# A change to a kernel

A Trainium2 kernel in raw Bass. Each change is traced through the code before it is run; then its result is given, and at the end why.

## The inputs

The reference program's inputs, by name, type and shape:

~~~text
L0_attn_h: float32 [2, 2048, 256]
L0_attn_gamma: float32 [256]
L0_attn_beta: float32 [256]
L0_attn_Wq: float32 [256, 1024]
L0_attn_bq: float32 [1024]
L0_attn_Wk: float32 [256, 1024]
L0_attn_bk: float32 [1024]
L0_attn_Wv: float32 [256, 1024]
L0_attn_bv: float32 [1024]
L0_attn_Wo: float32 [1024, 256]
L0_attn_bo: float32 [256]
L0_ffn_w_gate: int32 [768, 256]
L0_ffn_w_up: int32 [768, 256]
L0_ffn_w_down: int32 [256, 768]
~~~

## The kernel

This version passes the check below. Parts that the changes do not touch are left out, as marked.

~~~python
from contextlib import ExitStack
import concourse.bass as bass
from concourse import mybir
ALU = mybir.AluOpType
ACT = mybir.ActivationFunctionType
AX = mybir.AxisListType
F32 = mybir.dt.float32
F32R = mybir.dt.float32r
BF16 = mybir.dt.bfloat16
I32 = mybir.dt.int32
P = 128
BATCH, SEQ, DM = 2, 2048, 256
HEADS, DK = 16, 64
HALF = DK // 2
HID = 768
PAIRS = HEADS // 2
TT = SEQ // P
KC = DM // P
MC = HID // P
QK = 2 * P
TG = 4
GROUPS = TT // TG
NB = 512
BLOCKS = SEQ // NB
OC = HEADS * DK // P
SCALE = DK ** -0.5
DEQ = 1.0 / 127.0
EPS = 1e-5
MASKED = -1e30
UNITS = [(b, j, max(0, j - 4 * b) * P) for b in range(BLOCKS) for j in range(4 * b + 4)]
NU = len(UNITS)
MUNITS = [(t, c, min(NB, (t + 1) * P - c * NB)) for t in range(TT) for c in range(t // 4 + 1)]
NM = len(MUNITS)
GU = 2
NG = NU // GU
AHEAD = 18
SLOTS = 5
CHUNKS = BATCH * GROUPS
HALF_TILES = TG // 2
TURNS = GROUPS * KC
EARLY = 4
STAT_TILES = [(TG * g, TG * (g + 1)) for g in range(GROUPS)] + [(TT, 2 * TT)]
def units_to(b):
    return sum(4 * a + 4 for a in range(b))
XUSE = {0: "R3", 1: "M1", 2: "R0", 3: "Q0", 4: "K0", 5: "M2", 6: "R1", 7: "Q1", 8: "K1", 9: "V0", 10: "Q2", 11: "M3",
        12: "R2", 13: "K2", 14: "V1", 15: "Q3", 16: "V2", 17: "K3", 18: "V3", 19: "M0"}
SUMMED = {g: int(x[1]) for g, x in XUSE.items() if x[0] == "R"}
TURN_M = {g: int(x[1]) for g, x in XUSE.items() if x[0] == "M"}
PIECE = {g: (int(x[1]), "QK".index(x[0])) for g, x in XUSE.items() if x[0] in "QK"}
V_GROUPS = [g for g, x in XUSE.items() if x[0] == "V"]
BACK_PLACES = {6: [(9, 0), (10, 1), (11, 1), (13, 1), (14, 0), (15, 1), (16, 0), (18, 0)],
               7: [(3, 1), (5, 1), (8, 1), (9, 0), (11, 1), (14, 0), (16, 0), (18, 0)]}
V_PIECES = {it: {} for it in range(2 * PAIRS)}
for it in range(4):
    V_PIECES[it] = {(g, 0): (TT + 4 * it + i, 4 * it + i) for i, g in enumerate(V_GROUPS)}
    V_PIECES[PAIRS + it] = {(g, 0): (3 * TT + 4 * it + i, 4 * it + i) for i, g in enumerate(V_GROUPS)}
for it, places in BACK_PLACES.items():
    V_PIECES[it] = {place: (2 * TT + 8 * (it - 6) + i, 8 * (it - 6) + i) for i, place in enumerate(places)}
WV_LOAD = {(0, 2): 2, (0, 5): 3, (5, 3): 4, (5, 6): 5, (8, 2): 6, (8, 5): 7}
WV_SPLIT = {(0, 4): 2, (0, 7): 3, (5, 5): 4, (5, 8): 5, (8, 4): 6, (8, 7): 7}
def v_stored_for(it, chunk):
    return 0 if it < 4 else TT * (it // 4 - 1) + 4 * (chunk + 1)
EVICTED = {(g + 1) % NG: blk for g, blk in SUMMED.items()}
M_COUNT = [1 if g in (1, 5, 11, 19) else 3 if g in (3, 8, 13, 15) else 2 for g in range(NG)]
PROLOGUE_MAXIMA = 12
FIRST_COUNT = [2, 2, 2, 3, 3, 2, 2, 3, 3, 3, 3]
BLOCK_ENDS = [(units_to(b + 1) - 1) // GU for b in range(BLOCKS)]
HN_SPLIT = {(6, 7): 0, (6, 11): 1, (6, 16): 2, (7, 1): 3}
HN_LOAD = {(6, 5): 0, (6, 9): 1, (6, 14): 2, (6, 18): 3}
FFN_SPLIT = {5: 0, 7: 1, 9: 2, 11: 3}
OUT_SPLIT = {g: range(g - 12, g - 11) for g in range(12, 20)}
def postln_block_kernel(nc, h, gamma, beta, wqkv, bqk, bv, wo, bo, wgate_t, wup_t, wdown_t,
                        cos, sin, ident, masks, attn, hn_far, v_far, out):
    h, out = h.rearrange("b s d -> (b s) d"), out.rearrange("b s d -> (b s) d")
    with ExitStack() as ctx:
        def sb(name, shape, dt):
            return ctx.enter_context(nc.sbuf_tensor(name, shape, dt))
        def sem(name):
            return ctx.enter_context(nc.semaphore(name))
        with nc.sbuf_tensor("o_first_hi", [P, OC * NB], F32R) as o_first_hi:
# ... lines 81 to 87 left out
        ones_f = sb("ones_f", [P, DK], F32)
# ... lines 89 to 108 left out
        with ExitStack() as ctx_attn:
            def sba(name, shape, dt):
                return ctx_attn.enter_context(nc.sbuf_tensor(name, shape, dt))
            with nc.sbuf_tensor("hn_place", [P, 2, KC, SEQ], F32) as hn_place:
# ... lines 113 to 125 left out
            with nc.sbuf_tensor("qk1_place", [P, 2, KC, SEQ], F32) as qk1_place:
# ... lines 127 to 137 left out
        def split_sb(name, n):
            t = sb(name, [P, 2, n], F32R)
            return [t[:, 0, :], t[:, 1, :]]
# ... lines 141 to 145 left out
        with nc.sbuf_tensor("o_first_lo", [P, OC * NB], F32R) as o_first_lo:
# ... lines 147 to 163 left out
        with ExitStack() as ctx_ps:
            s_ps = ctx_ps.enter_context(nc.psum_tensor("s_ps", [P, 4, NB], F32))
            m_ps = ctx_ps.enter_context(nc.psum_tensor("m_ps", [P, 2, NB], F32))
            o_ps = ctx_ps.enter_context(nc.psum_tensor("o_ps", [P, NB], F32))
            x_ps = ctx_ps.enter_context(nc.psum_tensor("x_ps", [P, NB], F32))
# ... lines 169 to 171 left out
        gu_ps = ctx.enter_context(nc.psum_tensor("gu_ps", [P, 4, 512], F32))
        y_ps = ctx.enter_context(nc.psum_tensor("y_ps", [P, TG * DM], F32))[:, :]
        z_ps = ctx.enter_context(nc.psum_tensor("z_ps", [P, TG * DM], F32))[:, :]
# ... lines 175 to 218 left out
        scored = sem("scored")
        exped = sem("exped")
        summed = sem("summed")
        pv_done = sem("pv_done")
        o_out = sem("o_out")
# ... lines 224 to 259 left out
        FIRST, MIDDLE, SWITCH, LAST = "first", "middle", "switch", "last"
        def each_pair(engine, pair):
            kinds = {0: FIRST, PAIRS - 1: SWITCH, 2 * PAIRS - 1: LAST}
            for it in range(2 * PAIRS):
                pair(kinds.get(it, MIDDLE), it, it % 2, it % PAIRS, it // PAIRS)
        FINAL = 2 * PAIRS - 1
        def group_units(g):
            return range(GU * g, GU * g + GU)
        def group_maxima(kind, g):
            ns = range(AHEAD + sum(M_COUNT[:g]), AHEAD + sum(M_COUNT[:g + 1]))
            if kind is FIRST and ns[-1] < NM:
                return range(PROLOGUE_MAXIMA + sum(FIRST_COUNT[:g]), PROLOGUE_MAXIMA + sum(FIRST_COUNT[:g + 1]))
            return ns if kind is not LAST or ns[-1] < NM else []
        block = ctx.enter_context(nc.Block())
        @block.sync
        def _(sp):
            def load_input(batch, g):
                r0 = batch * SEQ + g * TG * P
                sp.dma_start(h_all[batch][:, TG * g:TG * (g + 1), :],
                             h[r0:r0 + TG * P, :].rearrange("(t p) d -> p t d", p=P))\
                  .then_inc(h_in[batch * GROUPS + g], 16)
            def load_w(cols):
                for j in range(2):
                    sp.dma_start(w_raw[:, :, j, :],
                                 wqkv[j, :, bass.ds(cols, P)].rearrange("(k p) n -> p k n", p=P)).then_inc(w_in, 16)
            def load_b(pr, par):
                sp.dma_start(b_qk[:, par, :], bqk[pr:pr + 1, :, :].rearrange("a p j -> p (a j)")).then_inc(b_in, 16)
            def load_wv(n, dst):
                four, k = n // KC % 2, n % KC
                sp.dma_start(dst, wqkv[2, k * P:(k + 1) * P, four * NB:(four + 1) * NB]).then_inc(wv_in, 16)
            def load_v(it, c0, c1, done):
                here, cols = slice(TG * c0, TG * c1), slice(it % 4 * P, (it % 4 + 1) * P)
                sp.dma_start(v[it % 2][:, here, :], v_far[it // 4, here, :, cols].rearrange("t p n -> p t n"))\
                  .then_inc(done, 16)
            def store_v(it, place):
                if place in V_PIECES[it]:
                    n, t = V_PIECES[it][place]
                    sp.wait_ge(v_done, n + 1)
                    sp.dma_start(v_far[n // TT, t, :, :], v_part[:, :]).then_inc(v_stored, 16)
            def load_ffn(dst, src, k, done):
                sp.dma_start(dst.rearrange("p (k n) -> p k n", k=k),
                             src.rearrange("(k p) n -> p k n", p=P)).then_inc(done, 16)
            def load_o(rows):
                sp.dma_start(o_raw[:, :, :], attn[:, bass.ds(rows, NB)].rearrange("(k p) n -> p k n", p=P))\
                  .then_inc(o_in, 16)
            def load_h(rows):
                sp.dma_start(h_g.rearrange("p (t d) -> p t d", t=TG),
                             h[bass.ds(rows, TG * P), :].rearrange("(t p) d -> p t d", p=P)).then_inc(hg_in, 16)
            def store_out(rows):
                sp.dma_start(out[bass.ds(rows, TG * P), :].rearrange("(t p) d -> p t d", p=P),
                             out_g.rearrange("p (t d) -> p t d", t=TG)).then_inc(out_stored, 16)
            def swap_halves(n, c, a):
                done = ((n * BLOCKS + c) * 2 + (a + 1))
                sp.wait_ge(qk_raw, done)
                for p in range(0, P, HALF):
                    q = p + HALF if p % DK == 0 else p - HALF
                    sp.dma_start(rot[p:p + HALF, a, :], qr[q:q + HALF, a, :]).then_inc(rot_in[a][c % 2], 16)
            def store_attn(it, head_rows, batch, blk):
                done = (it * BLOCKS + (blk + 2))
                sp.wait_ge(normed, done)
                n0 = batch * SEQ + blk * NB
                sp.dma_start(attn[bass.ds(head_rows, P), n0:n0 + NB], o_sum[:, :]).then_inc(o_stored, 16)
            def pair(kind, it, par, pr, batch):
                rows = (pr * P)
                for g in range(NG):
# ... lines 325 to 331 left out
                    if g == 2 and kind is not LAST:
                        coming = 1 if kind is SWITCH else pr + 2
                        split, coming, cols = (it + 2), (coming), (coming * P)
                        sp.wait_ge(w_lo, split)
# ... lines 336 to 351 left out
                    if g == 1 and kind is not FIRST:
                        turn = isinstance(pr, int) and pr == 0
                        store_attn(it - 1, (PAIRS - 1) * P if turn else (pr * P - P), batch - turn, BLOCKS - 1)
                    if g == 1 and kind is not LAST:
                        sp.wait_ge(pv_done, max(it * NG, 1))
# ... lines 357 to 409 left out
            each_pair(sp, pair)
            sp.wait_ge(scored, 2 * PAIRS * NU)
            load_h(0)
            store_attn(FINAL, (PAIRS - 1) * P, 1, BLOCKS - 1)
# ... lines 414 to 429 left out
            for t in range(0, TG, HALF_TILES):
                sp.wait_ge(tile_done, CHUNKS + 1 + t // HALF_TILES)
                r0 = (CHUNKS - 1) * NB + t * P
                sp.dma_start(out[r0:r0 + HALF_TILES * P, :].rearrange("(t p) d -> p t d", p=P),
                             out_g[:, t * DM:(t + HALF_TILES) * DM].rearrange("p (t d) -> p t d", t=HALF_TILES))\
                  .then_inc(out_stored, 16)
            sp.wait_ge(w_in, 32 * (BATCH * PAIRS + 1))
            sp.wait_ge(b_in, 16 * (BATCH * PAIRS + 1))
            sp.wait_ge(out_stored, 16 * (CHUNKS + 1) + 16)
        @block.gpsimd
        def _(pool):
            pool.wait_ge(primed, 1)
            def rest_wv(n, raw):
                pool.wait_ge(wv_hi, n + 1)
                nc.gpsimd.tensor_tensor(wv_hl[:, 1, n, :], raw, wv_hl[:, 0, n, :].bitcast(F32),
                                        ALU.subtract).then_inc(wv_lo, 1)
            def rest(i):
                g, k = i // KC, i % KC
                pool.wait_ge(a_hi, i + 1)
                nc.gpsimd.tensor_tensor(hn[:, 1, k, 512 * g:512 * (g + 1)], hn_f[i % 2],
                                        hn[:, 0, k, 512 * g:512 * (g + 1)].bitcast(F32), ALU.subtract)\
                  .then_inc(a_lo, 1)
            def remainders(c):
                here = slice(NB * c, NB * (c + 1))
                for a in range(2):
                    pool.wait_ge(qk_hi, 2 * c + a + 1)
                    nc.gpsimd.tensor_tensor(qk0[:, 2 + a, here], qc[:, c % 2, a, :], qk0[:, a, here].bitcast(F32),
                                            ALU.subtract).then_inc(qk_lo, 1)
            def pair(kind, it, par, pr, batch):
                for u in range(NU):
                    blk, j, q0 = UNITS[u]
                    if j == 0 and blk > 0:
                        continue
                    pool.wait_ge(exped, it * NU + (u + 1))
                    if j <= 1 and (kind is not FIRST or blk >= 2):
                        pool.wait_ge(r_done, it * BLOCKS + (blk - 1))
                    for a in range(2):
                        sums = acc[:, blk % 2, a, q0:NB]
                        probs = pt[:, u % SLOTS, a, q0:NB]
                        if j == 0:
                            last = nc.gpsimd.tensor_tensor(acc[:, 0, a, 0:P], probs[:, 0:P],
                                                           ones_f[:, 0:1].broadcast_to([P, P]), ALU.mult)
                            if a == 1:
                                last.then_inc(summed, 1)
                        elif j == 1:
                            last = nc.gpsimd.tensor_tensor(sums, pt[:, (u - 1) % SLOTS, a, q0:NB], probs, ALU.add)
                            if a == 1:
                                last.then_inc(summed, 4 if blk > 0 else 3)
                        else:
                            pool.wait_ge(summed, it * (2 * NU) + (2 * u + a - 1))
                            nc.gpsimd.tensor_tensor(sums, sums, probs, ALU.add).then_inc(summed, 1)
            rest(0)
            rest(1)
            rest_wv(0, wv_raw[:, :])
            rest_wv(1, v_part[:, :])
            for i in range(2, TURNS):
                rest(i)
            for c in range(BLOCKS):
                remainders(c)
            each_pair(pool, pair)
        @block.scalar
        def _(act):
            act.wait_ge(primed, 1)
            def root_input(n):
                t0, t1 = STAT_TILES[n]
                act.wait_ge(a_eps, n + 1)
                nc.scalar.activation(std[:, t0:t1], mv[:, t0:t1, 1], ACT.Sqrt).then_inc(a_std, 1)
            def weights(n, first=False):
                act.wait_ge(w_in, n * 32 + 32)
                if not first:
                    act.wait_ge(qk_proj, n * (2 * BLOCKS))
                nc.scalar.activation(w_hl[:, 0, :, :], w_raw[:, :, :, :].rearrange("p k j n -> p k (j n)"), ACT.Copy)\
                  .then_inc(w_hi, 1)
            def piece_hi(n, c, a, par):
                act.wait_ge(roped, n * (2 * BLOCKS) + (2 * c + a + 1))
                nc.scalar.activation(qk[par][:, a, NB * c:NB * (c + 1)], qc[:, c % 2, a, :], ACT.Copy)\
                  .then_inc(qk_hi, 1)
            def shifts(n, blk):
                act.wait_ge(m_turned, n * BLOCKS + (blk + 1))
                nc.scalar.activation(aux[:, :], x_ps[:, :], ACT.Copy).then_inc(aux_done, 1)
            def evict_o(n, blk):
                act.wait_ge(pv_done, n * NG + (BLOCK_ENDS[blk] + 1))
                act.wait_ge(o_stored, (n * BLOCKS + blk) * 16 + 16)
                nc.scalar.activation(o_sum[:, :], o_ps[:, :], ACT.Copy).then_inc(o_out, 1)
            def exp_unit(kind, it, u):
                blk, j, q0 = UNITS[u]
                if kind is not FIRST or u >= SLOTS:
                    act.wait_ge(pv_done, it * NG + ((u - SLOTS) // GU + 1))
                    act.wait_ge(summed, it * (2 * NU) + 2 * (u - SLOTS + 1))
                if kind is FIRST and u == 0:
                    act.wait_ge(a_turned, 2 * TURNS)
                act.wait_ge(scored, it * NU + (u + 1))
                two = 2 * (u % 2)
                nc.scalar.activation(pt[:, u % SLOTS, :, q0:NB], s_ps[:, two:two + 2, q0:NB], ACT.Exp, scale=SCALE)\
                  .then_inc(exped, 1)
            def split_wv(n, raw):
                if n >= KC:
                    act.wait_ge(v_proj, TT * (n // KC))
                act.wait_ge(wv_in, 16 * max(n + 1, KC))
                nc.scalar.activation(wv_hl[:, 0, n % KC, :], raw, ACT.Copy).then_inc(wv_hi, 1)
            def evict_v(n, bank, dst):
                act.wait_ge(v_proj, n + 1)
                nc.scalar.activation(dst, bank, ACT.Copy).then_inc(v_done, 1)
            def evict_v_first(c):
                for t in range(TG * c, TG * (c + 1)):
                    if t >= 4:
                        act.wait_ge(v_put[t % 4], 16 * (t // 4))
                    evict_v(t, v_bank[t % 2], v_parts[t % 4])
            def evict_v_piece(it, place):
                if place in V_PIECES[it]:
                    n = V_PIECES[it][place][0]
                    if n > TT:
                        act.wait_ge(v_stored, 16 * (n - TT))
                    evict_v(n, x_ps[:, :], v_part[:, :])
            def attn_hi(c, k, dst=o_t):
                act.wait_ge(o_in, c * 16 + 16)
                if dst is o_t:
                    act.wait_ge(y_done, c)
                nc.scalar.activation(dst[0][:, 512 * k:512 * (k + 1)], o_raw[:, k, :], ACT.Identity, bias=b_v[:, k:k + 1])\
                  .then_inc(c_hi, 1)
            def split_ffn(n):
                if n == 0:
                    act.wait_ge(wo_in, 16)
                else:
                    act.wait_ge(cw_in, 48)
                dst, raw = ((wo_hl, wo_raw), (wg_hl, wg_raw), (wu_hl, wu_raw), (wd_hl, wd_raw))[n]
                nc.scalar.activation(dst[0], raw, ACT.Copy).then_inc(cw_hi, 1)
            def pair(kind, it, par, pr, batch):
                for g in range(NG):
                    if g in EVICTED and (g != 1 or kind is not FIRST):
                        evict_o(it - 1 if g == 1 else it, EVICTED[g])
                    if g == 5 and kind is FIRST:
                        act.wait_ge(hn_stored, 16 * BLOCKS)
# ... lines 563 to 569 left out
                    if g in TURN_M and (g != NG - 1 or kind is not LAST):
                        shifts(it + 1 if g == NG - 1 else it, TURN_M[g])
                    evict_v_piece(it, (g, 0))
                    if (it, g) in WV_SPLIT:
# ... lines 574 to 583 left out
            def affine(i):
                g, k = i // KC, i % KC
                act.wait_ge(a_turned, i + 1)
                if i >= 2:
                    act.wait_ge(a_lo, i - 1)
                nc.scalar.activation(hn_f[i % 2], a_bank[i % 2], ACT.Identity,
                                     bias=bet[:, k:k + 1], scale=gam[:, k:k + 1]).then_inc(a_affine, 1)
                act.wait_ge(a_affine, i + 1)
                nc.scalar.activation(hn[:, 0, k, NB * g:NB * (g + 1)], hn_f[i % 2], ACT.Copy).then_inc(a_hi, 1)
            def next_affine(i):
                g, k = i // KC, i % KC
                act.wait_ge(a_turned, TURNS + i + 1)
                nc.scalar.activation(hn_next[:, k, NB * g:NB * (g + 1)], a_bank[i % 2], ACT.Identity,
                                     bias=bet[:, k:k + 1], scale=gam[:, k:k + 1]).then_inc(a_affine, 1)
            def next_hi(c, k):
                act.wait_ge(hn_in[c], 16)
                nc.scalar.activation(hn[:, 0, k, NB * c:NB * (c + 1)], hn_back[:, k, NB * c:NB * (c + 1)], ACT.Copy)\
                  .then_inc(a_hi, 1)
            def next_rows(g):
                act.wait_ge(next_shift, 1)
                for t in range(TG * g, TG * (g + 1)):
                    nc.scalar.activation(h_all[1][:, t, :], h_all[1][:, t, :], ACT.Identity,
                                         bias=next_mean[:, t:t + 1], scale=rstd[:, TT + t:TT + t + 1])\
                      .then_inc(next_norm, 1)
            def rounded(c):
                for a in range(2):
                    piece_hi(0, c, a, 0)
            nc.scalar.activation(pause_act[:, :], ones_f[:, 0:1], ACT.Sqrt)
            root_input(0)
            act.wait_ge(ln_in, 16 * 3)
# ... lines 614 to 647 left out
            def root(n):
                act.wait_ge(ln_eps, n + 1)
                nc.scalar.activation(ln_dev[:, :], ln_mv[:, :, 1], ACT.Sqrt).then_inc(ln_std, 1)
            def x1_in(c, keep, kept_before=True):
                for k in range(KC):
                    act.wait_ge(x_turned, c * KC + (k + 1))
                    nc.scalar.activation(x1_t[0][:, 512 * k:512 * (k + 1)], gu_bank[2 + k], ACT.Copy).then_inc(x_hi, 1)
                if kept_before:
                    act.wait_ge(z_added, c)
                nc.scalar.activation(x1_keep[keep], x1_g, ACT.Copy).then_inc(x_kept, 1)
# ... lines 658 to 674 left out
            def cycle(c, par, ahead=None):
                hidden(c, ahead)
                x1_in(c + 1, 1 - par)
                root(c * 2 + 1)
                if ahead is not None:
                    root(c * 2 + 2)
# ... lines 681 to 700 left out
        def _(dve):
            nc.vector.memset(ones_f[:, :], 1.0).then_inc(o_stored, 16)
            nc.vector.memset(ones_r[:, :].bitcast(F32), 1.0 / DK).then_inc(out_stored, 16)
            nc.vector.memset(mc[:, :, :, :], 0.0).then_inc(normed, 1)
# ... lines 705 to 707 left out
            def input_stats(t):
                if t % TG == 0:
                    dve.wait_ge(h_in[t // TG], 16)
                nc.vector.bn_stats(stats[:, t, :], h_all[t // TT][:, t % TT, :]).then_inc(a_stats, 1)
            def input_var(n):
                t0, t1 = STAT_TILES[n]
                dve.wait_ge(a_stats, t1)
                nc.vector.memset(pause[:, :], 0.0).then_inc(a_aggr, 1)
                for t in range(t0, t1):
                    nc.vector.bn_aggr(mv[:, t, :], stats[:, t, :]).then_inc(a_aggr, 1)
                dve.wait_ge(a_aggr, t1 + n + 1)
                nc.vector.tensor_scalar(mv[:, t0:t1, 1], mv[:, t0:t1, 1], EPS, None, ALU.add).then_inc(a_eps, 1)
            def input_inv(n):
                t0, t1 = STAT_TILES[n]
                dve.wait_ge(a_std, n + 1)
                nc.vector.reciprocal(rstd[:, t0:t1], std[:, t0:t1]).then_inc(a_rstd, 1)
            def input_group(g):
                for t in range(TG * g, TG * (g + 1)):
                    input_stats(t)
                if g < GROUPS:
                    input_var(g)
            def input_rows(g):
                input_inv(g)
                dve.wait_ge(a_rstd, g + 1)
                for t in range(TG * g, TG * (g + 1)):
                    nc.vector.tensor_scalar(h_all[0][:, t, :], h_all[0][:, t, :], mv[:, t, 0:1], rstd[:, t:t + 1],
                                            ALU.subtract, ALU.mult).then_inc(a_norm, 1)
            def weights(n):
                dve.wait_ge(w_hi, n + 1)
                nc.vector.tensor_tensor(w_hl[:, 1, :, :], w_raw[:, :, :, :].rearrange("p k j n -> p k (j n)"),
                                        w_hl[:, 0, :, :].bitcast(F32), ALU.subtract).then_inc(w_lo, 1)
            def maximum(n, m):
                t, c, w = MUNITS[m]
                dve.wait_ge(m_scored, n * NM + (m + 1))
                parts = t // TG + 1
                dst = mc[:, t // TG, t % TG, :] if parts == 1 else mpart[:, t % 2, :, c]
                nc.vector.tensor_reduce(dst, m_ps[:, :, 0:w], AX.X, ALU.max, negate=True).then_inc(maxed, 1)
                if parts > 1 and c == parts - 1:
                    dve.wait_ge(maxed, n * NM + (m + 1))
                    nc.vector.tensor_reduce(mc[:, t // TG, t % TG, :], mpart[:, t % 2, :, 0:parts],
                                            AX.X, ALU.min).then_inc(m_rows, 1)
            def rest_wv(n, raw):
                dve.wait_ge(wv_hi, n + 1)
                nc.vector.tensor_tensor(wv_hl[:, 1, n % KC, :], raw, wv_hl[:, 0, n % KC, :].bitcast(F32),
                                        ALU.subtract).then_inc(wv_lo, 1)
            def products(n, c, a, par, i):
                if c == 0 and a == 0:
                    dve.wait_ge(b_in, n * 16 + 16)
                dve.wait_ge(qk_proj, n * (2 * BLOCKS) + (2 * c + a + 1))
                nc.vector.scalar_tensor_tensor(qr[:, a, :], qk_bank[i][a], b_qk[:, par, a:a + 1],
                                               sin_sb[:, NB * c:NB * (c + 1)], ALU.add, ALU.mult).then_inc(qk_raw, 1)
                if c >= 2 or i == 2:
                    dve.wait_ge(qk_lo, n * (2 * BLOCKS) + (2 * c + a - 3))
                nc.vector.scalar_tensor_tensor(qc[:, c % 2, a, :], qk_bank[i][a], b_qk[:, par, a:a + 1],
                                               cos_sb[:, NB * c:NB * (c + 1)], ALU.add, ALU.mult).then_inc(cos_done, 1)
            def turned_sum(n, c, a):
                i = 2 * c + a
                dve.wait_ge(rot_in[a][c % 2], n * (BLOCKS * 32) + 64 * (c // 2 + 1))
                dve.wait_ge(cos_done, n * (2 * BLOCKS) + (i + 1))
                nc.vector.tensor_tensor(qc[:, c % 2, a, :], qc[:, c % 2, a, :], rot[:, a, :], ALU.add).then_inc(roped, 1)
            def piece_lo(n, c, a, par):
                here = slice(NB * c, NB * (c + 1))
                dve.wait_ge(qk_hi, n * (2 * BLOCKS) + (2 * c + a + 1))
                if n == 1 and c == 0 and a == 0:
                    dve.wait_ge(qk_lo, 2 * BLOCKS)
                nc.vector.tensor_tensor(qk[par][:, 2 + a, here], qc[:, c % 2, a, :], qk[par][:, a, here].bitcast(F32),
                                        ALU.subtract).then_inc(qk_lo, 1)
            def turn_sums(n, blk):
                dve.wait_ge(r_done, n * BLOCKS + (blk + 1))
                dve.wait_ge(normed, n * BLOCKS + (blk + 1))
                nc.vector.transpose(r_t[:, :], x_ps[:, :]).then_inc(r_turned, 1)
            def invert(n, blk):
                dve.wait_ge(r_turned, n * BLOCKS + (blk + 1))
                nc.vector.reciprocal(r_i[:, :], r_t[:, :].rearrange("p (c i) -> p c i", i=32)[:, :, 0])\
                  .then_inc(r_inv, 1)
                dve.wait_ge(r_inv, n * BLOCKS + (blk + 1))
                nc.vector.transpose(r_t[:, :], r_i[:, :].unsqueeze(2).broadcast_to([P, NB // 32, 32])).then_inc(r_back, 1)
            def divide(n, blk):
                dve.wait_ge(r_back, n * BLOCKS + (blk + 1))
                dve.wait_ge(o_out, n * BLOCKS + (blk + 1))
                nc.vector.tensor_tensor(o_sum[:, :], o_sum[:, :], r_t[:, :], ALU.mult).then_inc(normed, 1)
            def attn_lo(c, k, dst=o_t):
                here = slice(512 * k, 512 * (k + 1))
                dve.wait_ge(c_hi, c * OC + (k + 1))
                nc.vector.scalar_tensor_tensor(dst[1][:, here], o_raw[:, k, :], b_v[:, k:k + 1],
                                               dst[0][:, here].bitcast(F32), ALU.add, ALU.subtract)\
                  .then_inc(c_lo, 1)
            def split_ffn(n):
                dst, raw = ((wo_hl, wo_raw), (wg_hl, wg_raw), (wu_hl, wu_raw), (wd_hl, wd_raw))[n]
                dve.wait_ge(cw_hi, n + 1)
                nc.vector.tensor_tensor(dst[1], raw, dst[0].bitcast(F32), ALU.subtract).then_inc(cw_lo, 1)
            def pair(kind, it, par, pr, batch):
                for g in range(NG):
                    ended = EVICTED.get(g) if g != 1 or kind is not FIRST else None
                    if ended is not None:
                        turn_sums(it - 1 if g == 1 else it, ended)
                    if g - 1 in PIECE and kind is not LAST:
                        products(it + 1, *PIECE[g - 1], 1 - par, 2)
                    ms = group_maxima(kind, g)
                    for m in ms[:2]:
                        maximum(it, m) if m < NM else maximum(it + 1, m - NM)
                    if g - 2 in PIECE and kind is not LAST:
                        piece_lo(it + 1, *PIECE[g - 2], 1 - par)
# ... lines 811 to 817 left out
                    if ended is not None:
                        invert(it - 1 if g == 1 else it, ended)
                        divide(it - 1 if g == 1 else it, ended)
                    if g - 1 in PIECE and kind is not LAST:
                        turned_sum(it + 1, *PIECE[g - 1])
                    for m in ms[2:]:
                        maximum(it, m) if m < NM else maximum(it + 1, m - NM)
                    if g in FFN_SPLIT and kind is LAST:
                        split_ffn(FFN_SPLIT[g])
# ... lines 827 to 829 left out
            def next_lo(c, k):
                here = slice(NB * c, NB * (c + 1))
                dve.wait_ge(a_hi, TURNS + KC * c + (k + 1))
                nc.vector.tensor_tensor(hn[:, 1, k, here], hn_back[:, k, here], hn[:, 0, k, here].bitcast(F32),
                                        ALU.subtract).then_inc(a_lo, 1)
            def unturned(c):
                for a in range(2):
                    products(0, c, a, 0, c % 2)
            def turned(c):
                for a in range(2):
                    turned_sum(0, c, a)
            def next_means():
                dve.wait_ge(a_rstd, len(STAT_TILES))
                nc.vector.scalar_tensor_tensor(next_mean[:, :], mv[:, TT:2 * TT, 0], -1.0, rstd[:, TT:2 * TT],
                                               ALU.mult, ALU.mult).then_inc(next_shift, 1)
            def first_maxima(a, b):
                for m in range(a, b):
                    maximum(0, m)
# ... lines 848 to 877 left out
            def norm(x, n, rows_done, before=None, tiles=range(TG)):
                before, count = n * (2 * TG + 1) if before is None else before, len(tiles)
                for t in tiles:
                    nc.vector.bn_stats(ln_stat[:, t, :], x[:, t * DM:(t + 1) * DM]).then_inc(ln_stats, 1)
# ... lines 882 to 885 left out
                dve.wait_ge(ln_stats, before + (2 * count + 1))
                nc.vector.tensor_scalar(ln_mv[:, :, 1], ln_mv[:, :, 1], EPS, None, ALU.add).then_inc(ln_eps, 1)
                dve.wait_ge(ln_std, n + 1)
                nc.vector.reciprocal(ln_inv[:, :], ln_dev[:, :]).then_inc(ln_rstd, 1)
                dve.wait_ge(ln_rstd, n + 1)
                for t in tiles:
                    nc.vector.tensor_scalar(x[:, t * DM:(t + 1) * DM], x[:, t * DM:(t + 1) * DM],
                                            ln_mv[:, t, 0:1], ln_inv[:, t:t + 1],
                                            ALU.subtract, ALU.mult).then_inc(rows_done, 1)
            def add_residual(c, first=False):
                dve.wait_ge(hg_in, c * 16 + 16)
                dve.wait_ge(y_done, c + 1)
                if not first:
                    dve.wait_ge(x_kept, c)
                    dve.wait_ge(x_turned, c * KC)
                nc.vector.scalar_tensor_tensor(x1_g, h_g, 2.0, y_ps, ALU.mult, ALU.add).then_inc(x_added, 1)
            def first_norm(c, n):
                dve.wait_ge(x_added, c + 1)
                x3 = x1_g.rearrange("p (t d) -> p t d", t=TG)
                nc.vector.tensor_tensor(x3, x3, bo_sb[:, :].unsqueeze(1).broadcast_to([P, TG, DM]),
                                        ALU.add).then_inc(x_biased, 1)
                dve.wait_ge(x_biased, c + 1)
                norm(x1_g, n, ln_rows)
            def x1_lo(c):
                for k in range(KC):
                    dve.wait_ge(x_hi, c * KC + (k + 1))
                    nc.vector.tensor_tensor(x1_t[1][:, 512 * k:512 * (k + 1)], gu_bank[2 + k],
                                            x1_t[0][:, 512 * k:512 * (k + 1)].bitcast(F32), ALU.subtract)\
                      .then_inc(x_lo, 1)
            def hidden(c, ahead):
# ... lines 916 to 918 left out
                for m in range(MC + 1):
                    if m < MC:
# ... lines 921 to 924 left out
                        nc.vector.scalar_tensor_tensor(hid_f[m % 2], gu_bank[3 - 2 * (m % 2)], DEQ,
                                                       silu_g[m % 2], ALU.mult, ALU.mult).then_inc(hid_done, 1)
                    if m >= 1:
                        dve.wait_ge(hid_hi, c * MC + m)
# ... lines 929 to 933 left out
            def second_norm(c, par, n):
                dve.wait_ge(z_done, c + 1)
                dve.wait_ge(x_kept, c + 1)
                dve.wait_ge(out_stored, c * 16 + 16)
                nc.vector.scalar_tensor_tensor(out_g, z_ps, DEQ, x1_keep[par], ALU.mult, ALU.add).then_inc(z_added, 1)
                dve.wait_ge(z_added, c + 2)
                norm(out_g, n, out_rows)
                dve.wait_ge(out_rows, c * TG + TG)
                nc.vector.memset(pause[:, :], 0.0).then_inc(tile_done, 1)
            def last_norm(half):
# ... lines 944 to 950 left out
                nc.vector.scalar_tensor_tensor(out_g[:, here], z_ps[:, here], DEQ, x1_keep[c % 2][:, here],
                                               ALU.mult, ALU.add).then_inc(z_added, 1)
                dve.wait_ge(z_added, c + 2 + half)
                norm(out_g, 2 * CHUNKS - 1 + half, out_rows, before + half * (2 * HALF_TILES + 1), tiles)
                dve.wait_ge(out_rows, c * TG + HALF_TILES * (half + 1))
                nc.vector.memset(pause[:, :], 0.0).then_inc(tile_done, 1)
            def cycle(c, par, ahead=None):
                hidden(c, ahead)
                x1_lo(c + 1)
                second_norm(c - 1, 1 - par, c * 2 + 1)
                if ahead is not None:
                    add_residual(c + 2)
                    first_norm(c + 2, c * 2 + 2)
# ... lines 964 to 987 left out
        def _(pe):
            def product(dst, lhs, rhs, first=True, last=True):
                nc.tensor.matmul(dst, lhs[0], rhs[0], start=first, stop=False)
                nc.tensor.matmul(dst, lhs[1], rhs[0], start=False, stop=False)
                return nc.tensor.matmul(dst, lhs[0], rhs[1], start=False, stop=last)
            halves = (slice(0, DK), slice(DK, P))
            def turn_input(i):
                batch, g, k = i // TURNS, i % TURNS // KC, i % KC
                if k == 0:
                    pe.wait_ge(next_norm if batch else a_norm, TG * (g + 1))
                if i >= 2:
                    pe.wait_ge(a_affine, i - 1)
                for j in range(TG):
                    last = nc.tensor.transpose(a_bank[i % 2][:, j * P:(j + 1) * P],
                                               h_all[batch][:, TG * g + j, k * P:(k + 1) * P], id_f[:, :])
                last.then_inc(a_turned, 1)
            def project(n, c, a, i):
                here = slice(NB * c, NB * (c + 1))
                if c == 0 and a == 0:
                    pe.wait_ge(w_lo, n + 1)
                for k in range(KC):
                    last = product(qk_bank[i][a], [w_hl[:, x, k, a * P:(a + 1) * P] for x in range(2)],
                                   [hn[:, x, k, here] for x in range(2)], first=(k == 0), last=(k == KC - 1))
                last.then_inc(qk_proj, 1)
            def project_v(n, t, bank):
                pe.wait_ge(wv_lo, KC * (n // TT + 1))
                here = slice(P * t, P * (t + 1))
                for k in range(KC):
                    last = product(bank, [hn[:, x, k, here] for x in range(2)], [wv_hl[:, x, k, :] for x in range(2)],
                                   first=(k == 0), last=(k == KC - 1))
                last.then_inc(v_proj, 1)
# ... lines 1019 to 1033 left out
            def scores(kind, it, par, u):
                blk, j, q0 = UNITS[u]
                if kind is not FIRST or u >= 2:
                    pe.wait_ge(exped, it * NU + (u - 1))
                if j == 0:
                    pe.wait_ge(aux_done, it * BLOCKS + (blk + 1))
                    pe.wait_ge(qk_lo, it * (2 * BLOCKS) + 2 * (blk + 1))
                q, k = slice(NB * blk + q0, NB * (blk + 1)), slice(j * P, (j + 1) * P)
                two = 2 * (u % 2)
                dst = [s_ps[:, two + a, q0:NB] for a in range(2)]
                diag = j >= 4 * blk
                for a, rows in enumerate(halves):
# ... lines 1046 to 1049 left out
                    nc.tensor.matmul(dst[a], qk[par][rows, 3, k], qk[par][rows, 0, q], start=False, stop=False)
                for a, rows in enumerate(halves):
                    last = nc.tensor.matmul(dst[a], ones_r[rows, :], aux[rows, q0:NB], start=False, stop=not diag)
                if diag:
                    for x in range(2):
                        for a, rows in enumerate(halves):
                            last = nc.tensor.matmul(s_ps[:, two + a, q0 + DK * x:q0 + DK * (x + 1)],
                                                    mask_b[rows, x, :], id_b[rows, :], start=False, stop=x == 1)
                last.then_inc(scored, 1)
            def turn_maxima(n, blk):
                if blk == 0:
                    pe.wait_ge(maxed, n * NM + TG)
                else:
                    pe.wait_ge(m_rows, n * (TT - TG) + TG * blk)
                for t in range(TG):
                    for a, rows in enumerate(halves):
                        last = nc.tensor.matmul(x_ps[rows, t * P:(t + 1) * P], mc[:, blk, t, a:a + 1].broadcast_to([P, DK]),
                                                id_f[:, :], start=True, stop=True, skip_group_check=True)
                last.then_inc(m_turned, 1)
            def weigh(kind, it, par, g):
                for u in group_units(g):
                    blk, j, q0 = UNITS[u]
                    n = 4 * blk + 4
                    pe.wait_ge(exped, it * NU + (u + 1))
                    if j == 0:
                        if blk == 0:
                            pe.wait_ge(v_in, 16 * (it + 1))
                        if blk == BLOCKS - 1:
                            pe.wait_ge(v_in3, 16 * (it + 1))
                        if blk > 0 or kind is not FIRST:
                            pe.wait_ge(o_out, it * BLOCKS + blk)
                    for a, rows in enumerate(halves):
                        last = nc.tensor.matmul(o_ps[rows, q0:NB], v[par][:, j, rows], pt[:, u % SLOTS, a, q0:NB],
                                                start=(j == 0), stop=(j == n - 1), skip_group_check=True)
                last.then_inc(pv_done, 1)
            def sums(it, blk):
                pe.wait_ge(summed, it * (2 * NU) + 2 * units_to(blk + 1))
                for a, rows in enumerate(halves):
                    last = nc.tensor.matmul(x_ps[rows, :], ones_f[:, :], acc[:, blk % 2, a, :], start=True, stop=True)
                last.then_inc(r_done, 1)
            def pair(kind, it, par, pr, batch):
                nxt = kind is not LAST
                def shared_free(g, behind):
                    for place in range(2 * (NG * it + g) + behind - 1, -1, -1):
                        n, b, late = place // (2 * NG), place // 2 % NG, place % 2
                        if (b, late) in V_PIECES[n]:
                            pe.wait_ge(v_done, V_PIECES[n][b, late][0] + 1)
                            return
                        if late and b in SUMMED and (n, b) != (0, 0):
                            pe.wait_ge(r_turned, (n - 1 if b == 0 else n) * BLOCKS + (SUMMED[b] + 1))
                            return
                        if not late and b in PIECE and n < FINAL:
                            c, a = PIECE[b]
                            pe.wait_ge(cos_done, (n + 1) * (2 * BLOCKS) + (2 * c + a + 1))
                            return
                        if not late and b in TURN_M and (b < NG - 1 or n < FINAL):
                            pe.wait_ge(aux_done, (n + (b == NG - 1)) * BLOCKS + (TURN_M[b] + 1))
                            return
                    pe.wait_ge(aux_done, 1)
                def values_piece(g, behind):
                    if (g, behind) in V_PIECES[it]:
                        n, t = V_PIECES[it][g, behind]
                        if n >= 2 * TT:
                            pe.wait_ge(a_lo, TURNS + KC * (t // TG + 1))
                        shared_free(g, behind)
                        project_v(n, t, x_ps[:, :])
                for g in range(NG):
                    ms = group_maxima(kind, g)
                    us = group_units(g)
                    def some_maxima(which):
                        for m in which:
                            pe.wait_ge(maxed, it * NM + m)
                            maxima(it, par, m) if m < NM else maxima(it + 1, 1 - par, m - NM)
                    some_maxima(ms[:1])
                    scores(kind, it, par, us[0])
                    scores(kind, it, par, us[1])
                    some_maxima(ms[1:2])
                    if g in TURN_M and (g != NG - 1 or nxt):
                        shared_free(g, 0)
                        turn_maxima(it + 1 if g == NG - 1 else it, TURN_M[g])
                    if g in PIECE and kind is SWITCH:
                        pe.wait_ge(a_lo, TURNS + KC * (PIECE[g][0] + 1))
# ... lines 1132 to 1136 left out
                    if g > 0:
                        weigh(kind, it, par, g - 1)
                    elif kind is not FIRST:
                        weigh(kind, it - 1, 1 - par, NG - 1)
                    if g in SUMMED and (g > 0 or kind is not FIRST):
                        shared_free(g, 1)
                        sums(it - 1 if g == 0 else it, SUMMED[g])
                    values_piece(g, 1)
            def project_qk(c):
                pe.wait_ge(a_lo, 2 * (c + 1))
                if c >= 2:
                    pe.wait_ge(cos_done, 2 * (c - 1))
                for a in range(2):
                    project(0, c, a, c % 2)
            def project_v_first(t):
                if t >= 2:
                    pe.wait_ge(v_done, t - 1)
                project_v(t, t, v_bank[t % 2])
            def turn_chunk(c):
                for i in range(KC * c, KC * (c + 1)):
                    turn_input(i)
            def first_maximum(m):
                if m > 0:
                    pe.wait_ge(maxed, m)
                maxima(0, 0, m)
# ... lines 1162 to 1186 left out
            def project_out(c, src=o_t):
                for t in range(TG):
                    for k in range(OC):
                        last = product(y_ps[:, t * DM:(t + 1) * DM],
                                       [x[:, 512 * k + t * P:512 * k + (t + 1) * P] for x in src],
                                       [x[:, k * DM:(k + 1) * DM] for x in wo_hl], first=(k == 0), last=(k == OC - 1))
                last.then_inc(y_done, 1)
            def turn_x1(c):
                pe.wait_ge(ln_rows, c * TG + TG)
                for k in range(KC):
                    for t in range(TG):
                        last = nc.tensor.transpose(gu_bank[2 + k][:, t * P:(t + 1) * P],
                                                   x1_g[:, t * DM + k * P:t * DM + (k + 1) * P], id_f[:, :])
                    last.then_inc(x_turned, 1)
            def ffn_up(c, first=False):
                pe.wait_ge(x_lo, c * KC + KC)
                for m in range(MC):
                    if not first or m >= 2:
                        pe.wait_ge(hid_done, c * MC + (m - 1))
                    for dst, w in ((gu_bank[2 - 2 * (m % 2)], wg_hl), (gu_bank[3 - 2 * (m % 2)], wu_hl)):
                        for k in range(KC):
                            last = product(dst, [x[:, k * HID + m * P:k * HID + (m + 1) * P] for x in w],
                                           [x[:, 512 * k:512 * (k + 1)] for x in x1_t],
                                           first=(k == 0), last=(k == KC - 1))
                    last.then_inc(gate_up, 1)
            def ffn_down(c, halves_done=False):
                pe.wait_ge(hid_lo, c * MC + MC)
                pe.wait_ge(z_added, c + 1)
                for t in range(TG):
                    for m in range(MC):
                        last = product(z_ps[:, t * DM:(t + 1) * DM],
                                       [x[:, 512 * m + t * P:512 * m + (t + 1) * P] for x in hid_t],
                                       [x[:, m * DM:(m + 1) * DM] for x in wd_hl], first=(m == 0), last=(m == MC - 1))
                    if t == TG - 1 or halves_done and t == HALF_TILES - 1:
                        last.then_inc(z_done, 1)
            def next_turn(c):
                pe.wait_ge(hid_done, c * MC + (MC - 1))
                turn_x1(c + 1)
            def next_out(c):
                pe.wait_ge(c_lo, c * OC + 3 * OC)
                pe.wait_ge(x_added, c + 2)
                project_out(c + 2)
            def cycle(c, ahead):
                ffn_up(c)
                next_turn(c)
                if ahead:
                    next_out(c)
                ffn_down(c)
# ... lines 1235 to 1238 left out
            pe.wait_ge(r_turned, FINAL * BLOCKS + 3)
            sums(FINAL, BLOCKS - 1)
            turn_x1(0)
            ffn_up(0, True)
# ... lines 1243 to 1253 left out
_INS = ["h", "gamma", "beta", "wqkv", "bqk", "bv", "wo", "bo", "wgate_t", "wup_t", "wdown_t",
        "cos", "sin", "ident", "masks"]
def kernel(L0_attn_h, L0_attn_gamma, L0_attn_beta, L0_attn_Wq, L0_attn_bq, L0_attn_Wk, L0_attn_bk,
# ... lines 1257 to 1269 left out
    def with_first(a, n):
        return np.concatenate([a, a[..., :n]], axis=-1)
# ... lines 1272 to 1284 left out
    args = [nc.dram_tensor(f"in_{n}", arrays[n].shape, mybir.dt.from_np(arrays[n].dtype),
                           kind="ExternalInput").ap() for n in _INS]
    attn = nc.dram_tensor("attn", (HEADS * DK, BATCH * SEQ), F32, kind="Internal").ap()
    hn_far = nc.dram_tensor("hn_far", (P, KC, SEQ), F32, kind="Internal").ap()
    out = nc.dram_tensor("out", (BATCH, SEQ, DM), F32, kind="ExternalOutput").ap()
    v_far = nc.dram_tensor("v_far", (2 * PAIRS // 4, TT, P, NB), F32, kind="Internal").ap()
# ... lines 1291 to 1294 left out
~~~

## The check

Each version is built for the chip and then run in the instruction-level simulator with its race detector on. The run must end, and the outputs must be finite and agree with the reference within bounds. A version can fail by a data race, a semaphore race, a deadlock, NaN or inf, wrong values, a read of memory that it has not written, or a refusal by the build. The simulator fills memory that was never written with NaN and refuses most reads of bytes that still belong to an earlier tile.

## Change 1, to the kernel above

~~~diff
--- before.py
+++ after.py
@@ -463,21 +463,16 @@
                     pool.wait_ge(exped, it * NU + (u + 1))
                     if j <= 1 and (kind is not FIRST or blk >= 2):
                         pool.wait_ge(r_done, it * BLOCKS + (blk - 1))
-                    for a in range(2):
-                        sums = acc[:, blk % 2, a, q0:NB]
-                        probs = pt[:, u % SLOTS, a, q0:NB]
-                        if j == 0:
-                            last = nc.gpsimd.tensor_tensor(acc[:, 0, a, 0:P], probs[:, 0:P],
-                                                           ones_f[:, 0:1].broadcast_to([P, P]), ALU.mult)
-                            if a == 1:
-                                last.then_inc(summed, 1)
-                        elif j == 1:
-                            last = nc.gpsimd.tensor_tensor(sums, pt[:, (u - 1) % SLOTS, a, q0:NB], probs, ALU.add)
-                            if a == 1:
-                                last.then_inc(summed, 4 if blk > 0 else 3)
-                        else:
-                            pool.wait_ge(summed, it * (2 * NU) + (2 * u + a - 1))
-                            nc.gpsimd.tensor_tensor(sums, sums, probs, ALU.add).then_inc(summed, 1)
+                    sums, probs = acc[:, blk % 2, :, q0:NB], pt[:, u % SLOTS, :, q0:NB]
+                    if j == 0:
+                        nc.gpsimd.tensor_tensor(acc[:, 0, :, 0:P], probs[:, :, 0:P],
+                                                ones_f[:, 0:1].unsqueeze(1).broadcast_to([P, 2, P]), ALU.mult)
+                    elif j == 1:
+                        nc.gpsimd.tensor_tensor(sums, pt[:, (u - 1) % SLOTS, :, q0:NB], probs, ALU.add)\
+                          .then_inc(summed, 2)
+                    else:
+                        pool.wait_ge(summed, it * NU + u)
+                        nc.gpsimd.tensor_tensor(sums, sums, probs, ALU.add).then_inc(summed, 1)
             rest(0)
             rest(1)
             rest_wv(0, wv_raw[:, :])
@@ -515,7 +510,7 @@
                 blk, j, q0 = UNITS[u]
                 if kind is not FIRST or u >= SLOTS:
                     act.wait_ge(pv_done, it * NG + ((u - SLOTS) // GU + 1))
-                    act.wait_ge(summed, it * (2 * NU) + 2 * (u - SLOTS + 1))
+                    act.wait_ge(summed, it * NU + (u - SLOTS + 1))
                 if kind is FIRST and u == 0:
                     act.wait_ge(a_turned, 2 * TURNS)
                 act.wait_ge(scored, it * NU + (u + 1))
@@ -1083,7 +1078,7 @@
                                                 start=(j == 0), stop=(j == n - 1), skip_group_check=True)
                 last.then_inc(pv_done, 1)
             def sums(it, blk):
-                pe.wait_ge(summed, it * (2 * NU) + 2 * units_to(blk + 1))
+                pe.wait_ge(summed, it * NU + units_to(blk + 1))
                 for a, rows in enumerate(halves):
                     last = nc.tensor.matmul(x_ps[rows, :], ones_f[:, :], acc[:, blk % 2, a, :], start=True, stop=True)
                 last.then_inc(r_done, 1)
~~~

### Trace

1. The hunks in order.
 - Hunk 1 (gpsimd `pair`): the loop over `a` goes. Operands become `acc[:, blk % 2, :, q0:NB]` and `pt[:, u % SLOTS, :, q0:NB]`. The `j == 0` instruction has no increment, `j == 1` adds 2, and later units add 1. The self-wait becomes `it * NU + u`.
 - Hunk 2 (scalar `exp_unit`): the wait on `summed` becomes `it * NU + (u - SLOTS + 1)`. It guards the five `pt` slots.
 - Hunk 3 (tensor `sums`): the wait on `summed` becomes `it * NU + units_to(blk + 1)`. It guards `acc` before the matmul into `x_ps`.

2. Count of `summed` in one pair. `units_to` gives block starts 0, 4, 12, 24 and `NU` = 40.
 - Block 0: u=0 adds nothing, u=1 adds 2, u=2 adds 1 and u=3 adds 1. The total is 4.
 - Block 1: u=4 is skipped by `if j == 0 and blk > 0: continue`, u=5 adds 2 (total 6), and u=6 to 11 add 6 (total 12).
 - Block 2: u=12 is skipped, u=13 gives 14, and u=23 gives 24.
 - Block 3: u=24 is skipped, u=25 gives 26, and u=39 gives 40.
 - So after any unit with j >= 1 the value is `it * NU + u + 1`, and a pair ends at `(it + 1) * NU`. The old count was exactly twice this, with 1+3 or 4 at the head of a block. No drift accumulates over 16 pairs; the final value is 640.

3. The self-wait for j >= 2 is `pool.wait_ge(summed, it * NU + u)`. At u=2 the value needed is 2, which the u=1 instruction posts. At u=6 it is 6, posted by u=5. At u=39 it is 39, posted by u=38. The Trainium skill warns that consecutive Pool instructions are no barrier between the Q7 cores and that a dependency across cores needs a wait. Here the in-place `sums` operand is read after the previous unit's completion increment, and that increment now stands for both heads because one instruction covers both. The old a=1 wait for `2 * u` is therefore subsumed. The read-after-write on `acc` is closed by this line.

4. Does the missing increment at u=0 leave a write that nobody waits for?
 - The u=0 instruction writes `acc[:, 0, :, 0:P]` and reads `pt` slot 0, columns 0 to 127. The u=1 instruction has q0 = 128. It writes columns 128 to 511 and reads `pt` slot 0 and slot 1 there. The regions are disjoint, so the two need no order between themselves.
 - The readers of columns 0 to 127 come later: `sums(it, 0)` waits for `it * NU + 4`, above the u=1 increment. That increment fires only when all eight cores have completed u=1. Each core starts the next instruction only after finishing its share of the previous one, and both instructions span the same partitions, so the u=1 completion also covers u=0.
 - This is an ordering that the old code used within a unit as well: the a=0 instruction at j=0 and at j=1 posted nothing, and the a=1 instruction's increment stood for it. The new gap contains waits on `exped` and `r_done`, which can only delay u=1. The suspicion fails.

5. Can `exp_unit` overwrite a `pt` slot early? The first guarded trip is u=5, slot 0, waiting for `summed >= 1`.
 - The only first increment is the jump from 0 to 2 at u=1, whose instruction reads slot 0. So the wait is met only after u=0 and u=1 have read slot 0.
 - At u=6 the wait is for 2, the same jump, which also covers slot 1.
 - At u=9 it reuses slot 4, held by u=4 (block 1, j=0), read on Pool only by the u=5 sum through `pt[:, (u - 1) % SLOTS, ...]`. The wait is for 5; the value is 4 after u=3 and goes to 6 at u=5. It is met only after the deferred read.
 - At u=17 it needs 13: the value is 12 after u=11, then 14 at u=13, which read slot 12 % 5 = 2. At u=29 it needs 25: 24 becomes 26 at u=25.
 - In the next pair, u=0 waits for `NU - 4` = 36, posted by unit 35, which used slot 0. At u=4 it needs 40, posted by unit 39, slot 4. Every reuse matches its last reader on this side, and `pv_done` is untouched.

6. Can a cycle arise from the coarser count? `exp_unit` for u waits at worst for Pool to have done u-4, since a skipped u-5 is counted at u-4. Pool at u-4 waits for `exped` of u-4, which is issued before u. The block-head wait on `r_done`, for blk 2 at u=13, is `it * BLOCKS + 1`, meaning sums of block 0, which needs `summed` = 4 and not 13. For blk 3 at u=25 it is block 1's sum, which needs 12. For blk 0 of the next pair it is block 2's sum, which needs 24. All are below the waiting point, so no cycle closes.

7. Hunk 3 against the buffer. `sums(it, 3)` waits for `(it + 1) * NU`, met by unit 39 exactly. For block 1 the wait is 12, met by unit 11. `acc` half 0 is rewritten by block 2 at u=13 with q0=0, covering all 512 columns of both heads after block 0's matmuls raised `r_done`. Half 1 is rewritten by block 3 at u=25. At u=0 of a later pair the wait is `it * BLOCKS - 1`, which includes the previous block 2, the last reader of half 0. Block 0 itself fills columns 0 to 127 at u=0 and 128 to 511 at u=1, so nothing unwritten is read.

8. Is a semaphore race possible? All increments of `summed` come from the Pool queue in one sequence. With eight cores each FIFO, completions of successive increments follow that sequence. A wait for 1 or 5 is met by a jump of 2 from a single instruction, not by alternatives. An increment above 1 on a Pool instruction was already built before (3 and 4), so 2 is no new form.

9. Operand legality. `probs[:, :, 0:P]` is [128, 2, 128]. `ones_f[:, 0:1].unsqueeze(1)` is [128, 1, 1], broadcast to [128, 2, 128]. The output `acc[:, 0, :, 0:P]` is [128, 2, 128]. The add operands are [128, 2, 512 - q0] on all three sides. The two heads are a free-dimension step inside a partition, and the partition stays in dim 0 as the Trainium skill requires. All operands lie in SBUF and none in PSUM. `ones_f` is set before `primed`-gated work and its bytes are those used earlier.

10. Left-out lines: parts of the engines' `pair`, `scores`, `hidden` and `maxima` are not printed, so a further wait on `summed` there cannot be excluded. Every printed wait on it (Pool, Scalar, Tensor) has been rescaled.

11. Weighing. The halved count is consistent at the block heads, in middle units and across pairs. The riskiest new access is the unsignalled u=0 write of `acc` columns 0 to 127, closed by `pe.wait_ge(summed, it * NU + units_to(blk + 1))`, which lies beyond the u=1 completion. The slot reuse after a skipped j=0 unit is closed by the jump of 2. No printed line yields a fault; the forecast is a pass.

Verdict before the run: it passes the check (chance of passing: 92 in 100).

### Result

The version passed the check. It also gave the right result on a Trainium2 chip.

## Why change 1 passed

A near version failed with a data race:

~~~text
RaceCondition: Single-core race (core 0)
WRITE(pt) without proper synchronization with prior op READ(pt) which is Pool instruction #25, but this WRITE is only synchronized with Pool instructions through #24.
Prior Instruction I-1240 :  PL TensorTensor wait:S[exped]>=2 out=[dt.float32@acc_set+128:[[2048, 128], [512, 2], [1, 384]]] in=[dt.float32@pt_set+128:[[5120, 128], [512, 2], [1, 384]], dt.float32@pt_set+1152:[[5120, 128], [512, 2], [1, 384]]] op=AluOpType.add  update:S[summed]++1
[cut]
~~~

From that version to this one:

~~~diff
--- before.py
+++ after.py
@@ -467,9 +467,8 @@
                     if j == 0:
                         nc.gpsimd.tensor_tensor(acc[:, 0, :, 0:P], probs[:, :, 0:P],
-                                                ones_f[:, 0:1].unsqueeze(1).broadcast_to([P, 2, P]), ALU.mult)\
-                          .then_inc(summed, 1)
+                                                ones_f[:, 0:1].unsqueeze(1).broadcast_to([P, 2, P]), ALU.mult)
                     elif j == 1:
                         nc.gpsimd.tensor_tensor(sums, pt[:, (u - 1) % SLOTS, :, q0:NB], probs, ALU.add)\
-                          .then_inc(summed, 2 if blk > 0 else 1)
+                          .then_inc(summed, 2)
                     else:
                         pool.wait_ge(summed, it * NU + u)
~~~

The weak point is `pt` slot 0, which Pool reads twice in block 0. Unit 0 reads columns 0 to 127. Unit 1 reads columns 128 to 511 through `pt[:, (u - 1) % SLOTS, :, q0:NB]`. ScalarE refills the slot at u=5 after `act.wait_ge(summed, it * NU + (u - SLOTS + 1))`, which is `summed >= 1`. In this version unit 0 posts nothing and unit 1 carries `.then_inc(summed, 2)`, so the count goes from 0 to 2 only when both reads are over.

The near version posted 1 at unit 0 and 1 at unit 1 (`2 if blk > 0 else 1`). Its totals after unit 1 were the same, but 1 was reached while unit 1 could still be reading slot 0. Its message fits: the prior read is the Pool add waiting for `exped` >= 2, with inputs `pt_set+128` (slot 0, column 128) and `pt_set+1152` (slot 1, column 128) and an update of 1. The `WRITE(pt)` was ordered only through Pool #24, one instruction earlier. The message does not name the writer; it is likely the exponential of u=5.

The rule comes from the code and the message: the count that frees a slot must not be reachable before its last reader completes. Later blocks keep it because their j=0 unit is skipped and j=1 posts 2.

The trace in hindsight. The forecast was right. Step 5 decided it: it took the first guarded trip, u=5, and closed it with "the jump from 0 to 2 at u=1, whose instruction reads slot 0", exactly what the near version lacked. Recounted: 4, 12, 24 and 40 at the block ends, 640 after 16 pairs, and waits of 13 at u=17 and 25 at u=29. Steps 6 and 7 left out block 1 of a later pair, where u=5 waits for `r_done` >= `it * BLOCKS`, the previous block 3 sum; that closes too. Step 9 on `primed` and step 10 on further waits rested on left-out lines. The pass settles both for the simulator, and the chip run also gave the right result.

To carry over. When the increments of a semaphore that frees ring slots are merged or rescaled, check for each slot that the value its refill waits for cannot be reached before the last reader, including a later unit that reads the previous unit's slot; equal totals do not show this.
